# A change to a kernel

A Trainium2 kernel in raw Bass. Each change is traced through the code before it is run; then its result is given, and at the end why.

## The inputs

From the reference program:

~~~python
kernel_name = 'mk_macaron_d1_jaxref_r4_d4a4eb'
~~~

The reference program's inputs, by name, type and shape:

~~~text
L0_attn_x: float32 [2, 2048, 256]
L0_attn_norm_w: float32 [256]
L0_attn_W_in: float32 [1024, 256]
L0_attn_conv_w: float32 [512, 1, 4]
L0_attn_conv_b: float32 [512]
L0_attn_W_dt: float32 [512, 512]
L0_attn_b_dt: float32 [512]
L0_attn_W_B: float32 [16, 512]
L0_attn_W_C: float32 [16, 512]
L0_attn_A_log: float32 [512, 16]
L0_attn_D_param: float32 [512]
L0_attn_W_out: float32 [256, 512]
L0_attn_residual_scale: float32 []
L0_ffn_w1: float32 [1024, 256]
L0_ffn_b1: float32 [1024]
L0_ffn_w2: float32 [256, 1024]
L0_ffn_b2: float32 [256]
~~~

## The kernel

This version passes the check below. Parts that the changes do not touch are left out, as marked.

~~~python
import math
from collections import namedtuple
from contextlib import ExitStack
import concourse.bass as bass
from concourse import mybir
F32 = mybir.dt.float32
F32R = mybir.dt.float32r
ALU = mybir.AluOpType
ACT = mybir.ActivationFunctionType
AX = mybir.AxisListType
P = 128
B, L, D = 2, 2048, 256
E = 512
N = 16
H = 1024
TAPS = 4
KD, KE, KH = D // P, E // P, H // P
TT = 256
TILES = L // TT
G = B * TT // P
COLS = B * TT
S = 10
W = S + 1
ROWS = KE * B * N
# ... lines 25 to 38 left out
Pre = namedtuple("Pre", """sync gpsimd tensor scalar vector dt_u store_last stored order turn_of
    ring_done ring_read sg_out xc_out r_out u_out dt_out bc_out u_ready r_ready x1_ready t2_done t3_done conv_steps xc_ready
    zT_ready yT_ready dt_place""")
def pre_stage(nc, dram, w, areas, banks, sem):
    own, first, second, spare = areas
    RING, GF, XT = 4, 4, 3
    LAST = TILES - 1
# ... lines 46 to 56 left out
    yT = first.put("yT", [P, KD, COLS])
    x1 = first.put("x1", [P, G, D])
    r = spare.put("r", [P, G, D])
    zn = spare.put("zn", [P, G, D])
    xbuf = second.put("xbuf", [P, KE, B, TAPS - 1 + TT])
    cv = second.put("cv", [P, KE, COLS])
    win = second.put("win", [P, KD, 2 * E])
    zT = second.put("zT", [P, KD, COLS])
    wdt = second.put("wdt", [P, KE, E])
    sg = second.put("sg", [P, KE, COLS])
    xc = second.put("xc", [P, 2, KE, COLS])
    v = second.put("v", [P, KE, COLS])
    dt_place = second.offset
    dt = second.put("dt", [P, KE, COLS])
    u = second.put("u", [P, KE, COLS])
    bcs = second.put("bcs", [P, P])
    wbc = own.put("wbc", [P, KE, 2 * N])
    convw = own.put("convw", [P, KE, TAPS])
    convb = own.put("convb", [P, KE])
    bdt = own.put("bdt", [P, KE])
    normw = own.put("normw", [P, KD])
    dtbias = own.put("dtbias", [P, 1])
    warm = own.put("warm", [P, 1])
    vz, rz, s1, s2 = (own.put(f"ln2_{n}", [P, G]) for n in ("vz", "rz", "s1", "s2"))
    ln1 = Rows(own, sem, "ln1")
    ln2 = Rows(own, sem, "ln2")
    raw1 = sg[:].rearrange("p a c -> p (a c)").rearrange("p (k h) -> p k h", k=KD)
    raw2 = xc[:, 0].rearrange("p a (c d) -> p (a c) d", d=D)
    w1n = u[:].rearrange("p a (c d) -> p (a c) d", d=D)
    w2n = dt[:].rearrange("p a c -> p (a c)").rearrange("p (k h) -> p k h", k=KD)
    pad = cv
    raw1_in, raw2_in, w1n_in, w2n_in, b_in, p_in, padded = (
        sem(n) for n in ("raw1_in", "raw2_in", "w1n_in", "w2n_in", "b_in", "p_in", "padded"))
    filled, consts, set_up, pad_zero, halo_done = (
        sem(n) for n in ("filled", "consts", "set_up", "pad_zero", "halo_done"))
    signs, sums, means, warmed = (sem(n) for n in ("signs", "sums", "means", "warmed"))
    xn_ready, t1_done, hi_ready, lo_ready = (sem(n) for n in ("xn_ready", "t1_done", "hi_ready", "lo_ready"))
    ring_done, ring_read = sem("ring_done"), sem("ring_read")
    split_hi, split_lo = sem("split_hi"), sem("split_lo")
    dn_done, yT_ready, t2_done, x1_ready = (sem(n) for n in ("dn_done", "yT_ready", "t2_done", "x1_ready"))
    ln2_steps, rz_ready, r_ready, zn_ready = (sem(n) for n in ("ln2_steps", "rz_ready", "r_ready", "zn_ready"))
    vz_ready = sem("vz_ready")
    t3_done, zT_ready, conv_steps, xc_ready = (sem(n) for n in ("t3_done", "zT_ready", "conv_steps", "xc_ready"))
    th_ready, dt_ready, u_ready = sem("th_ready"), sem("dt_ready"), sem("u_ready")
    r_out, sg_out, bc_out, dt_out, u_out = (sem(n) for n in ("r_out", "sg_out", "bc_out", "dt_out", "u_out"))
    x_in = [sem(f"x_in{q}") for q in range(XT)]
    xc_out = [sem(f"xc_out{q}") for q in range(2)]
    order = [("up", i, m) for i in range(2) for m in range(KH)]
    for i in range(TILES):
        if i >= 1:
            order.append(("bc", i - 1, 0))
        order += [("x", i, m) for m in range(KE)]
        if i >= 1:
            order.append(("bt", i - 1, 0))
        if 1 <= i < LAST:
            order += [("up", i + 1, m) for m in range(KH)]
        order += [("gate", i, m) for m in range(KE)]
        order += [("dt", i, m) for m in range(KE)]
    order += [("bc", TILES - 1, 0), ("bt", TILES - 1, 0)]
    use = {what: n for n, what in enumerate(order)}
    CONV = KE * TAPS
    def steps(i):
        return bass.ds(i * TT, TT)
# ... lines 120 to 125 stand in the diff
        sp.wait_ge(u_ready, i + 1)
        store(sp, "u", u[:], u_out, i)
    def store_last(sp, k):
        name, tile, ready, done = ("dt", dt, dt_ready, dt_out) if k < KE else ("u", u, u_ready, u_out)
        c = k % KE
        sp.wait_ge(ready, LAST + 1)
        sp.dma_start(dram[name][:, c * B:(c + 1) * B, steps(LAST)],
# ... lines 133 to 143 stand in the diff
        dve.tensor_tensor(u[:], dt[:], xc[:, i % 2], ALU.mult).then_inc(u_ready, 1)
    def sync(sp, scan, post):
        def load_x(i, *batches):
            if i >= XT:
                sp.wait_ge(x1_ready, i - XT + 1)
            for b in batches:
                sp.dma_start(xt[i % XT][:, 2 * b:2 * b + 2, :],
                             dram["x"][b, steps(i), :].rearrange("(h p) d -> p h d", p=P)
                             ).then_inc(x_in[i % XT], 16)
        def store_r(i):
            sp.wait_ge(r_ready, G * (i + 1))
            for b in range(B):
                sp.dma_start(dram["r"][b, steps(i), :].rearrange("(h p) d -> p h d", p=P),
                             r[:, 2 * b:2 * b + 2, :]).then_inc(r_out, 16)
        def store_bc(i):
            sp.wait_ge(ring_read, use["bc", i, 0] + 1)
            for q in range(G):
                t = i * TT + q % 2 * P
                sp.dma_start(dram["bc"][:, q // 2, t:t + P], bcs[q * 2 * N:(q + 1) * 2 * N, :]).then_inc(bc_out, 16)
        load_x(0, 0)
        sp.dma_start(raw1[:, 0], dram["w1T"][0:P]).then_inc(raw1_in, 16)
        sp.dma_start(w1n[:, 0:4], dram["w1"][0:H // 2].rearrange("(m p) k -> p m k", p=P)).then_inc(w1n_in, 16)
        load_x(1, 0, 1)
        sp.dma_start(w.b1[:], dram["b1"]).then_inc(b_in, 16)
        sp.dma_start(raw2, dram["w2T"].rearrange("(k p) d -> p k d", p=P)).then_inc(raw2_in, 16)
        sp.dma_start(w.b2[:], dram["b2"]).then_inc(b_in, 16)
        sp.dma_start(w2n, dram["w2"].rearrange("(k p) h -> p k h", p=P)).then_inc(w2n_in, 16)
        for dst, src in ((win[:], dram["winT"].rearrange("(k p) m -> p k m", p=P)),
                         (convw[:], dram["convw"]), (convb[:], dram["convb"]),
                         (normw[:], dram["normw"]), (bdt[:], dram["bdt"]),
                         (wdt[:], dram["wdtT"].rearrange("(k p) m -> p k m", p=P)),
                         (wbc[:], dram["wbcT"].rearrange("(k p) m -> p k m", p=P))):
            sp.dma_start(dst, src).then_inc(p_in, 16)
        load_x(2, 0, 1)
        sp.wait_ge(pad_zero, 1)
        n = LP - L
        zero = pad[:].rearrange("p a c -> p (a c)")[:, 0:KE * B * n].rearrange("p (a c) -> p a c", c=n)
        sp.dma_start(dram["dt"][:, :, L:LP], zero).then_inc(padded, 16)
        sp.dma_start(dram["u"][:, :, L:LP], zero).then_inc(padded, 16)
        sp.dma_start(dram["bc"][:, :, L:LP], zero[0:2 * N, 0:B, :]).then_inc(padded, 16)
        for b in range(B):
            sp.dma_start(dram["ub"][b, L:L + S].rearrange("t v x -> (t v) x"),
                         pad[0:S * SPLITS].rearrange("p a c -> p (a c)")[:, 0:ROW]).then_inc(padded, 16)
        store_r(0)
        for i in range(TILES):
            if i + XT < TILES:
                load_x(i + XT, 0, 1)
            if i >= 1:
                store_bc(i - 1)
            if i in (6, 7):
                scan.load_piece(sp, i - 5)
                for half in range(2):
                    scan.store_piece(sp, i - 6, half)
            if i >= 2:
# ... lines 198 to 215 stand in the diff
                sp.wait_ge(padded, 80)
                scan.load_first(sp)
        store_bc(LAST)
    def gpsimd(pool, scan):
        pool.memset(w.ident[:], 0.0).then_inc(filled, 1)
        pool.memset(w.mhalf[:], -0.5).then_inc(filled, 1)
        pool.wait_ge(filled, 2)
        pool.affine_select(out=w.ident[:], in_=w.ident[:], compare_op=ALU.not_equal, fill=1.0,
                           base=0, pattern=[[-1, P]], channel_multiplier=1).then_inc(consts, 1)
        def rstd1(i):
            pool.wait_ge(ln1.var_ready, i + 1)
            if i >= 1:
                pool.wait_ge(xn_ready, G * i)
            pool.tensor_tensor(ln1.rs[:], ln1.ve[:], w.mhalf[:], ALU.pow).then_inc(ln1.rstd_ready, 1)
        def norm2(i):
            pool.wait_ge(vz_ready, i + 1)
            if i >= 1:
                pool.wait_ge(zn_ready, G * i)
            pool.tensor_tensor(rz[:], vz[:], w.mhalf[:], ALU.pow).then_inc(rz_ready, 1)
            if i >= 1:
                pool.wait_ge(ln2_steps, 2 * i)
            pool.tensor_tensor(ln2.rs[:], ln2.ve[:], w.mhalf[:], ALU.pow).then_inc(ln2.rstd_ready, 1)
            pool.wait_ge(ln2.rstd_ready, i + 1)
            if i >= 1:
                pool.wait_ge(r_out, 32 * i)
                pool.wait_ge(r_ready, G * i)
            pool.tensor_scalar(s1[:], ln2.rs[:], 1.0, None, ALU.add).then_inc(ln2_steps, 1)
            pool.tensor_tensor(s2[:], ln2.mv[:, :, 0], ln2.rs[:], ALU.mult).then_inc(ln2_steps, 1)
            pool.wait_ge(ln2_steps, 2 * i + 2)
            for k in range(G):
                pool.tensor_scalar(r[:, k, :], x1[:, k, :], s1[:, k:k + 1], s2[:, k:k + 1],
                                   ALU.mult, ALU.subtract).then_inc(r_ready, 1)
        rstd1(0)
        rstd1(1)
        norm2(0)
        for i in range(TILES):
            if i + 2 < TILES:
                rstd1(i + 2)
            if i >= 1:
                scan.spread_b(pool, i - 1, 0, 2)
            if i + 1 < TILES:
                norm2(i + 1)
            if i >= 1:
                scan.spread_b(pool, i - 1, 2, G)
    def tensor(pe, scan):
        def fill(what):
            n = use[what]
            if n >= RING:
                pe.wait_ge(ring_read, n - RING + 1)
            return psR[:, n % RING, :]
        def turn_xn(i):
            pe.wait_ge(xn_ready, G * (i + 1))
            for k in range(KD):
                for q in range(G):
                    mm = pe.transpose(psT[:, k, q * P:(q + 1) * P], xn[:, q, k * P:(k + 1) * P], w.ident[:])
                mm.then_inc(t1_done, 1)
        def up(i):
            pe.wait_ge(hi_ready, KD * (i + 1))
            pe.wait_ge(lo_ready, KD * (i + 1))
            for m in range(KH):
                out = fill(("up", i, m))
                for k in range(KD):
                    for half in range(2):
# ... lines 279 to 316 left out
        def project_dt(i, m0, m1):
            for m in range(m0, m1):
                out = fill(("dt", i, m))
                for k in range(KE):
                    mm = pe.matmul(out, wdt[:, k, m * P:(m + 1) * P], xc[:, i % 2, k, :],
                                   start=(k == 0), stop=(k == KE - 1))
                mm.then_inc(ring_done, 1)
        def project_last():
            for x in range(2):
                pe.wait_ge(xc_ready, 2 * LAST + x + 1)
                for m in range(KE):
                    out = fill(("dt", LAST, m)) if x == 0 else psR[:, use["dt", LAST, m] % RING, :]
                    for k in (2 * x, 2 * x + 1):
                        mm = pe.matmul(out, wdt[:, k, m * P:(m + 1) * P], xc[:, LAST % 2, k, :],
# ... lines 331 to 333 left out
        def project_bc(i):
            out = fill(("bc", i, 0))
            for k in range(KE):
                for q in range(G):
                    mm = pe.matmul(out[q * 2 * N:(q + 1) * 2 * N, 0:P], wbc[:, k, :],
                                   xc[:, i % 2, k, q * P:(q + 1) * P], start=(k == 0), stop=(k == KE - 1),
                                   tile_position=(0, q * 2 * N))
# ... lines 341 to 355 left out
        for i in range(TILES):
# ... lines 357 to 370 left out
            if i < LAST:
                pe.wait_ge(xc_ready, 2 * (i + 1))
# ... lines 373 to 381 left out
    def scalar(act, scan, post):
# ... lines 383 to 414 left out
        def silu_xc(i, *halves):
            for c in halves:
                act.wait_ge(conv_steps, CONV * i + (c + 1) * KE * TAPS // 2)
                if i >= 2 and c == 0:
                    act.wait_ge(xc_out[i % 2], 16 * (i // 2))
                    act.wait_ge(u_ready, i - 1)
                act.activation(xc[:, i % 2, 2 * c:2 * c + 2, :], cv[:, 2 * c:2 * c + 2, :],
                               ACT.Silu).then_inc(xc_ready, 1)
        def silu_gate(i):
            if i >= 1:
                act.wait_ge(sg_out, 16 * i)
            for m in range(KE):
                src = held(("gate", i, m))
                act.activation(sg[:, m, :], src, ACT.Silu).then_inc(ring_read, 1)
# ... lines 429 to 434 left out
        def tanh_v(i):
            act.wait_ge(ring_read, use["dt", i, KE - 1] + 1)
            act.activation(v[:], v[:], ACT.Tanh, scale=SHARP / (DT_HALF + 1e-8),
                           bias=dtbias[:]).then_inc(th_ready, 1)
# ... lines 439 to 446 left out
        def copy_bt(i):
            src = held(("bt", i, 0))
            if i == LAST:
                act.wait_ge(ring_read, use["bt", i, 0])
            scan.copy_bt(act, i, src[:, 0:P].rearrange("p (q n) -> p q n", n=2 * N)[:, :, 0:N], ring_read)
        act.dma_start(xt[0][:, 2:4, :], dram["x"][1, steps(0), :].rearrange("(h p) d -> p h d", p=P)
                      ).then_inc(x_in[0], 16)
        act.dma_start(raw1[:, 1], dram["w1T"][P:2 * P]).then_inc(raw1_in, 16)
        act.dma_start(w1n[:, 4:8], dram["w1"][H // 2:H].rearrange("(m p) k -> p m k", p=P)).then_inc(w1n_in, 16)
        act.wait_ge(raw1_in, 32)
        act.activation(w.s1[:], raw1, ACT.Sign).then_inc(signs, 1)
        act.wait_ge(set_up, 1)
        act.activation(warm[:], dtbias[:], ACT.Gelu).then_inc(warmed, 1)
        high_x(0)
        act.wait_ge(b_in, 32)
        act.wait_ge(means, 1)
        gelus(0, 0, 4)
        act.wait_ge(raw2_in, 16)
        act.activation(w.s2[:], raw2, ACT.Sign).then_inc(signs, 1)
        gelus(0, 4, KH)
        high_x(1)
        act.wait_ge(means, 3)
        scale_y(0, 0)
        scale_y(0, 1)
        gelus(1, 0, KH)
        act.wait_ge(p_in, 16 * 7)
        act.wait_ge(set_up, 1)
        for i in range(TILES):
            copy_z(i)
            if i == LAST:
                scan.tanhs(act, 0, 24, 30)
            if i in (6, 7):
                scan.high_piece(act, i - 6, psD[:, 0], 0, E)
            if i >= 1:
                copy_bc(i - 1)
            if i < LAST:
                copy_x(i, 0, KE)
                if i >= 1:
                    copy_bt(i - 1)
            else:
                for m in range(KE):
                    copy_x(i, m, m + 1)
                    if m < KE - 1:
                        scan.tanhs(act, 0, 30 + 2 * m, 32 + 2 * m)
                copy_bt(i - 1)
                scan.tanhs(act, 0, 36, 41)
            if 1 <= i < LAST:
                gelus(i + 1, 0, KH)
            if i + 2 < TILES:
                high_x(i + 2)
            if i < LAST:
                silu_xc(i, 0, 1)
                silu_gate(i)
                scale_y(i + 1, 0)
            else:
                silu_xc(i, 0)
                silu_gate(i)
                silu_xc(i, 1)
            if i >= 1:
                tanh_v(i - 1)
            if i < LAST:
                scale_y(i + 1, 1)
            if i == 4:
                scan.decay_rates(act)
                post.residual_scale(act)
            if i == LAST - 1:
# ... lines 513 to 527 stand in the diff
            if i >= 1:
                dve.wait_ge(t1_done, KD * i)
            for k in range(G):
                dve.tensor_scalar(xn[:, k, :], xt[i % XT][:, k, :], ln1.mv[:, k, 0:1], ln1.rs[:, k:k + 1],
                                  ALU.subtract, ALU.mult).then_inc(xn_ready, 1)
        def stats1(i):
            dve.wait_ge(x_in[i % XT], 32 * (i // XT + 1))
            if i >= 1:
                dve.wait_ge(xn_ready, G * i)
            ln1.on_dve(dve, xt[i % XT], i, 1e-5)
        def low_x(i):
            for k in range(KD):
                dve.wait_ge(hi_ready, KD * i + k + 1)
                dve.tensor_tensor(xT[:, 1, k, :], psT[:, k, :], xT[:, 0, k, :].bitcast(F32),
                                  ALU.subtract).then_inc(lo_ready, 1)
        def split_g(i, m0, m1):
            if i >= 1 and m0 == 0:
                dve.wait_ge(dn_done, KD * i)
            for m in range(m0, m1):
                dve.wait_ge(ring_read, use["up", i, m] + 1)
                dve.tensor_copy(g[:, 0, m, :], gf[:, m % GF, :]).then_inc(split_hi, 1)
                dve.wait_ge(split_hi, KH * i + m + 1)
                dve.tensor_tensor(g[:, 1, m, :], gf[:, m % GF, :], g[:, 0, m, :].bitcast(F32),
                                  ALU.subtract).then_inc(split_lo, 1)
        def residual(i):
            dve.wait_ge(t2_done, i + 1)
            if i >= 1:
                dve.wait_ge(r_ready, G * i)
                dve.wait_ge(zn_ready, G * i)
            dve.tensor_tensor(x1[:], psN[:], xt[i % XT][:], ALU.add).then_inc(x1_ready, 1)
            dve.wait_ge(x1_ready, i + 1)
            if i >= 1:
                dve.wait_ge(ln2_steps, 2 * i)
                dve.wait_ge(rz_ready, i)
            ln2.on_dve(dve, x1, i, 1e-5)
            dve.tensor_scalar(vz[:], ln2.mv[:, :, 1], 1.0 + 1e-6, 1e-6 * 1e-5, ALU.mult, ALU.add).then_inc(vz_ready, 1)
        def apply2(i):
            dve.wait_ge(rz_ready, i + 1)
            if i >= 1:
                dve.wait_ge(t3_done, KD * i)
            for k in range(G):
                dve.tensor_scalar(zn[:, k, :], x1[:, k, :], ln2.mv[:, k, 0:1], rz[:, k:k + 1],
                                  ALU.subtract, ALU.mult).then_inc(zn_ready, 1)
        def convolve(i, part):
            if i >= 1 and part == 0:
                dve.wait_ge(xc_ready, 2 * i)
            n = CONV * i + part * CONV // 2
            for c0 in (2 * part,):
                for tap in range(TAPS):
                    for c in (c0, c0 + 1):
                        if tap == 0:
                            dve.wait_ge(ring_read, use["x", i, c] + 1)
                        else:
                            dve.wait_ge(conv_steps, n - 1)
                        out = cv[:, c, :].rearrange("p (b t) -> p b t", b=B)
                        src = xbuf[:, c, :, tap:tap + TT]
                        if tap == 0:
                            dve.tensor_scalar(out, src, convw[:, c, 0:1], convb[:, c:c + 1],
                                              ALU.mult, ALU.add).then_inc(conv_steps, 1)
                        else:
                            dve.scalar_tensor_tensor(out=out, in0=src, scalar=convw[:, c, tap:tap + 1],
                                                     in1=out, op0=ALU.mult, op1=ALU.add
                                                     ).then_inc(conv_steps, 1)
# ... lines 591 to 602 left out
        dve.memset(dtbias[:], -DT_MID * SHARP / (DT_HALF + 1e-8)).then_inc(set_up, 1)
# ... lines 604 to 622 left out
        for i in range(TILES):
# ... lines 624 to 640 left out
            if i >= 1:
                dt_u(dve, i - 1)
# ... lines 643 to 649 left out
    return Pre(sync, gpsimd, tensor, scalar, vector, dt_u, store_last, stored, order, use,
               ring_done, ring_read, sg_out, xc_out, r_out, u_out, dt_out, bc_out, u_ready, r_ready, x1_ready, t2_done,
               t3_done, conv_steps, xc_ready, zT_ready, yT_ready, dt_place)
# ... lines 653 to 657 left out
NCH = KE * N
# ... lines 659 to 668 left out
ROW = E + N * W
LAST_EVEN = (UNITS - 6 - B) // (QB * B) - 2
assert LAST_EVEN % 2 == 0 and (NB - 1) % QB == 0
Scan = namedtuple("Scan", """sync gpsimd tensor scalar vector load_first load_units tanhs decay_rates decay_scale masks
    decay_ready y_out y_copied squares load_piece turn_piece high_piece low_piece store_piece ut_lo
# ... lines 674 to 696 left out
def scan_stage(nc, dram, w, areas, banks, sem, pre):
    own, first, second, spare = areas
    dtc = own.put("dtc", [P, 2, KE * B, DB * S])
    bc = [own.put(f"bc{q}", [P, B, N, S]) for q in range(RING)]
# ... lines 701 to 704 left out
    bt = own.put("bt", [P, G, N])
    bts = own.put("bts", [P, 2, G, N], F32R)
    spread = own.put("spread", [P, 2, 2, N, W], F32R)
# ... lines 708 to 716 left out
    b0 = own.put("b0", [P, B, N, 2])
# ... lines 718 to 726 left out
    EDGE = COLS - 2 * N * W
# ... lines 728 to 743 left out
    norm_ready, hc_ready, y_summed, y_copied = (sem(n) for n in ("norm_ready", "hc_ready", "y_summed", "y_copied"))
# ... lines 745 to 759 left out
    def relayout(sp, c):
        sp.wait_ge(pre.bc_out, 16 * G * (tile_of((c + 1) * CT) + 1))
        for b in range(B):
            sp.dma_start(
                dram["blk"][c * CB:(c + 1) * CB, b, :, :].rearrange("k n t -> n k t"),
                dram["bc"][N:2 * N, b, c * CT:(c + 1) * CT].rearrange("n (k t) -> n k t", t=S)
# ... lines 766 to 772 left out
    def load_bc(sp, j):
        sp.dma_start(bc[j % RING][:], dram["blk"][j:j + 1].rearrange("o b n t -> o (b n t)")
                     .broadcast_to([P, B * N * S])).then_inc(bc_in[j % RING], 16)
# ... lines 776 to 786 left out
    def load_first(sp):
# ... lines 788 to 792 left out
        for b in range(B):
            sp.dma_start(b0[:, b], dram["bc"][0:N, b:b + 1, 0:2].rearrange("n b t -> b n t")
                         .broadcast_to([P, N, 2])).then_inc(s_in, 16)
# ... lines 796 to 799 left out
    def load_units(sp):
        sp.wait_ge(ub_zero, URING)
        for m in range(URING):
            load_unit(sp, m)
# ... lines 804 to 859 left out
    def spread_b(pool, i, q0, q1):
# ... lines 861 to 870 left out
        for q in range(q0, q1):
            if G * i + q >= 2:
                pool.wait_ge(b_out[q % 2], 2 * 16 * ((G * i + q) // 2))
            pool.tensor_tensor(
                spread[:, q % 2], bts[:, :, q].bitcast(F32).unsqueeze(3).broadcast_to([P, 2, N, W]),
                mask[:, (i * TT // P + q % 2) % (S // 2)].unsqueeze(1).unsqueeze(1).broadcast_to([P, 2, N, W]),
# ... lines 877 to 904 left out
    def sync(sp, pre, post):
# ... lines 906 to 913 left out
        after = {piece_unit(k) // B: k for k in range(B, PIECES)}
# ... lines 915 to 922 left out
                y_at[x0 + QP if x0 in dt_at else x0] = c
        for j in range(NB):
            c, k = j // CB, j % CB
            dc, dk = chunk_of(j)
            if j in dt_at:
                sp.wait_ge(tanh_done, (dt_at[j][0] - 1) * NCH)
                load_dt(sp, dt_at[j][0], dt_at[j][1:])
            if 1 <= j <= 2 * KE:
                pre.store_last(sp, j - 1)
            if j in (6, 8, 10, 12):
                store_b(sp, TILES - 1, j // 2 - 3, j // 2 - 2)
            if k == 1 and c + 2 < CHUNKS:
                relayout(sp, c + 2)
            if j - QP in after and after[j - QP] < 2 * B:
                store_piece(sp, after[j - QP], 1)
            for m in ((j + 1) * B + URING - B, (j + 1) * B + URING - B + 1):
                if m < UNITS:
                    load_unit(sp, m)
            if j - QP in after and after[j - QP] >= 2 * B:
                store_piece(sp, after[j - QP], 1)
            if j - 3 in after:
                store_piece(sp, after[j - 3], 0)
            if j - 4 in after and after[j - 4] + 1 < PIECES:
                load_piece(sp, after[j - 4] + 1)
            if j + RING - 1 < NB:
                if (j + RING - 1) % CB == 0:
                    sp.wait_ge(blk_out, ((j + RING - 1) // CB + 1) * 32)
                if j > 0:
                    sp.wait_ge(hc_ready, j * B)
                load_bc(sp, j + RING - 1)
            if j in y_at:
                store_y(y_at[j], CQ)
            if dc == DCHUNKS - 1 and dk in (3, 5, 6, 8, 10, 11, 13, 14):
                sp.wait_ge(decay_ready, (j - 1) * B)
                post.fetch(sp, dk // 10, {3: "y", 5: "xc", 6: "sg", 8: "r", 10: "y", 11: "xc", 13: "sg", 14: "r"}[dk])
        last = (QUADS - 1) // CQ
        for c in range(len(y_at), last):
            store_y(c, CQ)
        store_y(last, QUADS - last * CQ)
    def gpsimd(pool):
        pool.memset(ones[:], 1.0 / CLAMP ** 2).then_inc(consts, 1)
        def norm(m):
            b = m % B
            if m >= B:
                pool.wait_ge(carry_ready, m - B + 1)
            pool.wait_ge(q_held, m + 1)
            pool.tensor_tensor(rc[:, b:b + 1], qs[:, b:b + 1], w.mhalf[:, 0:1], ALU.pow).then_inc(norm_ready, 1)
        def weigh(m):
            j, b = m // B, m % B
            pl, at = quad_of(j)
            if b == 0:
                pool.wait_ge(bc_in[j % RING], 16 * (j // RING + 1))
            for x in range(2):
                pool.wait_ge(h_ready[x], m + B + 1)
            if b == 0 and at == 0 and pl >= 2:
                pool.wait_ge(y_summed, pl - 1)
            pool.tensor_tensor(
                hc[:, pl % 2, :, at * S:(at + 1) * S]
                .rearrange("p (c b n) e -> p c b n e", c=KE, b=B)[:, :, b],
                state(m)[:, :, 0:S].rearrange("p (c n) e -> p c n e", c=KE),
                bc[j % RING][:, b].unsqueeze(1).broadcast_to([P, KE, N, S]),
                ALU.mult).then_inc(hc_ready, 1)
        norm(0)
# ... lines 986 to 992 stand in the diff
                norm(m + 1)
            if m >= 1:
                weigh(m - 1)
            if m in (8, 12, 16, 20):
                spread_b(pool, TILES - 1, m // 4 - 2, m // 4 - 1)
        weigh(UNITS - 1)
    def tensor(pe, post):
        def total(m):
            b = m % B
            pe.wait_ge(sq_ready, m + 1)
            if m >= 1:
                pe.wait_ge(q_held, m)
            pe.matmul(psQ[:, b:b + 1], ones[:], ss[:, b:b + 1], start=True, stop=True).then_inc(sum_ready, 1)
        def inputs(m):
            pe.wait_ge(ub_in[m % URING], 16 * (m // URING + 1))
            for c in range(KE):
                if m >= B and c % (KE // 2) == 0:
                    pe.wait_ge(h_ready[c // (KE // 2)], m + 1)
                mm = pe.matmul(psI[m % B][:, c * N * W:(c + 1) * N * W], ub[m % URING][:, c * P:(c + 1) * P],
                               ub[m % URING][:, E:], start=True, stop=True)
            mm.then_inc(inp_ready, 1)
        def readout(p, n0, n1):
            if n0 == 0:
                pe.wait_ge(hc_ready, (quad_start(p) + quad_blocks(p)) * B)
                if p == QUADS - 1:
                    pe.wait_ge(q_held, UNITS)
                elif y_before(p) >= 0:
                    pe.wait_ge(y_copied, y_before(p) + 1)
            wide = quad_blocks(p) * S
            for n in range(n0, n1):
                rhs = hc[:, p % 2].rearrange("p (c n) t -> p c n t", n=N)[:, :, n, 0:wide]
                mm = pe.matmul(banks[:, y_bank(p), 0:KE * B * wide], w.ident[:], rhs,
                               start=(n == 0), stop=(n == N - 1))
            if n1 == N:
                mm.then_inc(y_summed, 1)
        def keep_busy(times):
            for _ in range(times):
                pe.matmul(banks[:, 5, 0:KE * B * QB * S], w.ident[:], w.s1[:, 0, 0:KE * B * QB * S].bitcast(F32),
                          start=True, stop=True)
        pieces = {piece_unit(k): k for k in range(B, PIECES)}
        each = N // (QB * B)
        pe.wait_ge(consts, 1)
# ... lines 1035 to 1045 stand in the diff
                total(m + B)
                inputs(m + B)
            if m >= UNITS - 6:
                q, k = (m - UNITS + 6) // 2, (m - UNITS + 6) % 2 * (KE // 2)
                pe.wait_ge(ut_lo, halves(PIECES))
                pe.wait_ge(y_copied, LAST_EVEN + 1)
                post.project(pe, 0, q, k, k + KE // 2)
            if m == UNITS - 1:
                post.project(pe, 0, G - 1, 0, KE)
            p, part = (m - B) // (QB * B), (m - B) % (QB * B)
            if p >= 0:
                readout(p, part * each, (part + 1) * each)
            if m < QB * B + B:
                keep_busy(2 if m < B else 1)
            for x in range(2):
                if m - x in pieces:
                    turn_piece(pe, pieces[m - x], psT, x * KE // 2, (x + 1) * KE // 2)
            for c in range(KE):
                if m - 4 - c in pieces:
                    subtract_high(pe, pieces[m - 4 - c], psT, c)
        readout(QUADS - 1, 0, N)
    def decay_rates(act):
        act.wait_ge(a_in, 16)
        act.activation(a16[:], a16[:], ACT.Tanh, scale=SHARP / (A_HALF + 1e-8)).then_inc(a_steps, 1)
        act.wait_ge(a_steps, 1)
        act.activation(a16[:], a16[:], ACT.Exp, scale=A_HALF / SHARP).then_inc(a_steps, 1)
    def decay_scale(dve):
        dve.wait_ge(a_steps, 2)
        dve.tensor_scalar(a16[:], a16[:], -SHARP / (DTA_HALF + 1e-8), None, ALU.mult).then_inc(a_steps, 1)
    def tanhs(act, c, lo, hi):
        if lo == 0:
            act.wait_ge(dt_in[c % 2], 32 * (c // 2 + 1))
            if c == 0:
                act.wait_ge(a_steps, 3)
        for r in range(lo, hi):
            if c >= 1 and r // GR < blocks_of(c - 1):
                act.wait_ge(decay_ready, (first_of(c - 1) + r // GR + 1) * B)
            k = r // N
            act.activation(
                tanh_rows(c, r),
                dtc[:, c % 2, k * B:(k + 1) * B, 0:blocks_of(c) * S].rearrange("p b (k e) -> p k b e", e=S),
                ACT.Tanh, scale=a16[:, r:r + 1]).then_inc(tanh_done, 1)
    def squares(act, m):
        b = m % B
        for x in range(2):
            act.wait_ge(h_ready[x], m + 1)
        if m >= B:
            act.wait_ge(sum_ready, m - B + 1)
        act.activation(sq[:, b, :], state(m - B)[:, :, S], ACT.Square,
                       accum_out=ss[:, b:b + 1]).then_inc(sq_ready, 1)
    def scalar(act, pre, post):
        def decays(m):
            j, b = m // B, m % B
            c, k = chunk_of(j)
            if k == 0 and b == 0:
                act.wait_ge(tanh_done, (c + 1) * NCH)
            if m >= DRING:
                act.wait_ge(h_ready[1], m - DRING + B + 1)
            act.activation(
                decay[:, m % DRING].rearrange("p (g i e) -> p g i e", g=DB, e=W)[:, :, :, 1:],
                tanh_block(j, b), ACT.Exp, scale=DTA_HALF / SHARP).then_inc(decay_ready, 1)
        def copy_y(p):
            wide = quad_blocks(p) * S
# ... lines 1109 to 1129 left out
            spare = FB * GR + m - 1
            if c == 0 and FB * GR <= spare < NCH:
                half.append(spare)
            return c + 1, half, due
        pieces = {piece_unit(k): k for k in range(B, PIECES)}
        for m in range(AHEAD):
            decays(m)
        for m in range(UNITS):
            c, rows, due = rows_at(m)
            if m == 1:
                act.wait_ge(pre.r_out, 32 * TILES)
            if m + B < UNITS:
                squares(act, m + B)
            for r in rows:
                tanhs(act, c, r, r + 1)
            for n in due:
                if n < UNITS:
                    decays(n)
            p, late = divmod(m - QB * B - B, QB * B)
            if p >= 0 and late == (1 if p <= LAST_EVEN else 0):
                copy_y(p)
            if m - UNITS + 16 in (0, 3, 6, 9):
                post.scale_xc(act, (m - UNITS + 16) // 3)
            for x in range(2):
                if m - 2 - x in pieces:
                    high_piece(act, pieces[m - 2 - x], psT, x * E // 2, (x + 1) * E // 2)
                if m - 8 - x in pieces:
                    copy_low(act, pieces[m - 8 - x], psT, x * E // 2, (x + 1) * E // 2)
        for p in range(QUADS - 2, QUADS):
            copy_y(p)
    def vector(dve, pre, post):
        def clamp(m):
            b = m % B
            dve.wait_ge(sum_ready, m + 1)
            dve.tensor_scalar(qs[:, b:b + 1], psQ[:, b:b + 1], 3.0e38, 1.0, ALU.min, ALU.max).then_inc(q_held, 1)
        def carry(m):
            b = m % B
            dve.wait_ge(norm_ready, m + 1)
            dve.wait_ge(inp_ready, m + 1)
            dve.tensor_scalar(inp(m)[:, :, 0], state(m - B)[:, :, S], rc[:, b:b + 1], None, ALU.mult
                              ).then_inc(carry_ready, 1)
        def scan(m, x):
            if x == 0:
                dve.wait_ge(decay_ready, m + 1)
                if m >= 2 * B:
                    dve.wait_ge(hc_ready, m - 2 * B + 1)
                dve.wait_ge(carry_ready, m + 1)
            half = slice(x * HR * W, (x + 1) * HR * W)
            dve.tensor_tensor_scan(state(m).rearrange("p r e -> p (r e)")[:, half], decay[:, m % DRING, half],
                                   psI[m % B][:, half], 0.0, ALU.mult, ALU.add).then_inc(h_ready[x], 1)
        dve.wait_ge(pre.xc_ready, 2 * TILES)
        dve.wait_ge(pre.zT_ready, KD * TILES)
        dve.wait_ge(pre.yT_ready, KD * TILES)
        dve.wait_ge(pre.ring_done, pre.turn_of["gate", TILES - 1, KE - 1] + 1)
        dve.memset(decay[:].rearrange("p q (r e) -> p (q r) e", e=W)[:, :, 0], 0.0).then_inc(zeroed, 1)
        dve.wait_ge(s_in, 48)
        for b in range(B):
            for x in range(2):
                kh = slice(x * KE // 2, (x + 1) * KE // 2)
                dve.tensor_tensor(
                    state(b - B)[:, x * HR:(x + 1) * HR, S].rearrange("p (c n) -> p c n", n=N),
                    u0[:, :, 0].rearrange("p (c b) -> p b c", b=B)[:, b, kh].unsqueeze(2)
                    .broadcast_to([P, KE // 2, N]),
# ... lines 1193 to 1201 stand in the diff
            if B <= m + 1 < UNITS:
                clamp(m + 1)
            scan(m, 1)
            k = m - UNITS + 15
            if k in (0, 3, 6, 9):
                post.skip_first(dve, k // 3)
            if k in (1, 4, 7, 10):
                post.gate_first(dve, k // 3)
    return Scan(sync, gpsimd, tensor, scalar, vector, load_first, load_units, tanhs, decay_rates, decay_scale, masks,
                decay_ready, y_out, y_copied, squares, load_piece, turn_piece, high_piece, low_piece,
                store_piece, ut_lo, spread_b, store_b, copy_bt, b_split, clear_units)
Post = namedtuple("Post", """sync gpsimd tensor scalar vector load_params fetch project residual_scale residual_steps
    scale_xc skip_first gate_first""")
def post_stage(nc, dram, out, w, areas, banks, sem, pre, scan):
    own, first, second, spare = areas
    GF, MID, LAST = 4, 6, TILES - 1
    psT, psX, psM, psD = banks[:, 0:2], banks[:, 2:4].rearrange("p k (h d) -> p (k h) d", d=D), banks[:, 4:6], banks[:, 6:8]
    dpar = own.put("dpar", [P, KE])
    rscale = own.put("rscale", [P, 1])
    ln = Rows(own, sem, "q_ln")
    ys, xc, sg, r = [], [], [], []
    for q in range(2):
        ys.append(first.put(f"q_ys{q}", [P, KE, COLS]))
        xc.append(first.put(f"q_xc{q}", [P, KE, COLS]))
        sg.append(first.put(f"q_sg{q}", [P, KE, COLS]))
        r.append(first.put(f"q_r{q}", [P, G, D]))
        if q == 0:
            wout = first.put("wout", [P, KE, D])
    x2 = first.put("q_x2", [P, 2, G, D])
    xn = first.put("q_xn", [P, G, D])
    xT = first.put("q_xT", [P, 2, KD, COLS], F32R)
    g = second.put("q_g", [P, 2, KH, COLS], F32R)
    gf = second.put("q_gf", [P, GF, COLS])
    yT = second.put("q_yT", [P, KD, COLS])
    res = second.put("q_res", [P, 2, G, D])
    par_in, w_in, scale_steps, scaled = sem("par_in"), sem("w_in"), sem("scale_steps"), sem("scaled")
    y_in, xc_in, sg_in, r_in = ([sem(f"{n}{q}") for q in range(2)] for n in ("y_in", "xc_in", "sg_in", "r_in"))
    skipped, gated, proj_done, x2_ready = (sem(n) for n in ("skipped", "gated", "proj_done", "x2_ready"))
    xn_ready, t1_done, hi_ready, lo_ready = (sem(f"q_{n}") for n in ("xn_ready", "t1_done", "hi_ready", "lo_ready"))
    up_done, gelu_done, split_hi, split_lo = (sem(f"q_{n}") for n in ("up_done", "gelu_done", "split_hi", "split_lo"))
    dn_done, yT_ready, t2_done, res_ready = (sem(f"q_{n}") for n in ("dn_done", "yT_ready", "t2_done", "res_ready"))
    stored = [sem(f"stored{q}") for q in range(2)]
    def steps(i):
        return bass.ds(i * TT, TT)
    def load_params(sp):
        sp.dma_start(dpar[:], dram["dpar"]).then_inc(par_in, 16)
        sp.dma_start(rscale[:], dram["rscale"].broadcast_to([P, 1])).then_inc(par_in, 16)
    def fetch(sp, i, what):
        def load(name, tile, done):
            sp.dma_start(tile[i % 2][:].rearrange("p a (b t) -> p (a b) t", b=B),
                         dram[name][:, :, steps(i)]).then_inc(done[i % 2], 16)
        if what == "y":
            if i >= 2:
                sp.wait_ge(proj_done, i - 1)
            chunk = quad_of(((i + 1) * TT - 1) // S)[0] // CQ
            for q in range(2):
                sp.wait_ge(scan.y_out[q], 16 * (chunk // 2 + (q <= chunk % 2)))
            load("y", ys, y_in)
        if what == "xc":
            sp.wait_ge(pre.xc_out[i % 2], 16 * (i // 2 + 1))
            load("xc", xc, xc_in)
        if what == "sg":
            sp.wait_ge(pre.sg_out, 16 * (i + 1))
# ... lines 1265 to 1275 left out
    def sync(sp):
        def store(i):
            for b in range(B):
                sp.wait_ge(res_ready, i + 1 + (b if i == LAST else 0))
                sp.dma_start(out[b, steps(i), :].rearrange("(h p) d -> p h d", p=P),
                             res[:, i % 2, 2 * b:2 * b + 2, :]).then_inc(stored[i % 2], 16)
        for i in range(TILES):
            if i + 2 < TILES:
                for what in ("y", "xc", "sg", "r"):
                    fetch(sp, i + 2, what)
            if i >= 1:
                store(i - 1)
        store(TILES - 1)
# ... lines 1289 to 1407 left out
    def skip(dve, i, k):
# ... lines 1409 to 1411 left out
        dve.scalar_tensor_tensor(out=ys[i % 2][:, k, :], in0=xc[i % 2][:, k, :],
# ... lines 1413 to 1419 left out
    def scale_xc(act, k):
# ... lines 1421 to 1426 left out
        act.activation(banks[:, 3], xc[0][:, k, :], ACT.Copy, scale=dpar[:, k:k + 1]).then_inc(scaled, 1)
# ... lines 1428 to 1544 left out
def build(nc, dram, out):
# ... lines 1546 to 1550 left out
    dram["xc"] = scratch("xc", (P, KE * B, L))
    dram["sg"] = scratch("sg", (P, KE * B, L))
    dram["y"] = scratch("y", (P, KE * B, LP))
    dram["bc"] = scratch("bc", (2 * N, B, LP))
    dram["blk"] = scratch("blk", (CHUNKS * CB, B, N, S))
# ... lines 1556 to 1567 left out
        pre = pre_stage(nc, dram, w, areas(), banks, sem)
        scan = scan_stage(nc, dram, w, areas(), banks, sem, pre)
# ... lines 1570 to 1628 left out
~~~

## The check

Each version is built for the chip and then run in the instruction-level simulator with its race detector on. The run must end, and the outputs must be finite and agree with the reference within bounds. A version can fail by a data race, a semaphore race, a deadlock, NaN or inf, wrong values, a read of memory that it has not written, or a refusal by the build. The simulator fills memory that was never written with NaN and refuses most reads of bytes that still belong to an earlier tile. The race detector takes semaphore waits and drains, with what follows from them, as order. Queue order serves between TensorE's matmuls and transposes, except in the row-tile case below; on another engine it does not order a compute instruction's write after an earlier compute instruction's read, whatever the distance. It also counts as data races, when nothing orders them, two engines on one PSUM bank and 32-partition quadrant, reads included; two matmuls from different row tiles of one tiling mode into one bank and quadrant; and two Pool instructions in which different Q7 cores both read or both write the same 16 partitions, the cores being counted from each operand's start partition. A wait on an engine's compute instruction covers its earlier compute instructions. Most reads of SBUF or PSUM bytes last written under another tensor's name are refused, padding included.

## Change 1, to the kernel above

~~~diff
--- before.py
+++ after.py
@@ -120,6 +120,9 @@
     def store(sp, name, tile, done, i):
         sp.dma_start(dram[name][:, :, steps(i)],
                      tile.rearrange("p a (b t) -> p (a b) t", b=B)).then_inc(done, 16)
+    def store_xc(sp, i):
+        sp.wait_ge(xc_ready, 2 * (i + 1))
+        store(sp, "xc", xc[:, i % 2], xc_out[i % 2], i)
     def store_dt_u(sp, i):
         sp.wait_ge(dt_ready, i + 1)
         store(sp, "dt", dt[:], dt_out, i)
@@ -133,11 +136,12 @@
                      tile[:, c, :].rearrange("p (b t) -> p b t", b=B)).then_inc(done, 16)
     def stored(i):
         return 16 * (i + 1) if i < LAST else 16 * (LAST + KE)
-    def dt_u(dve, i):
+    def dt_u(dve, i, between=lambda: None):
         dve.wait_ge(th_ready, i + 1)
         if i >= 1:
             dve.wait_ge(dt_out, 16 * i)
         dve.tensor_scalar(dt[:], v[:], DT_HALF / SHARP, DT_MID, ALU.mult, ALU.add).then_inc(dt_ready, 1)
+        between()
         dve.wait_ge(dt_ready, i + 1)
         if i >= 1:
             dve.wait_ge(u_out, 16 * i)
@@ -198,18 +202,21 @@
                 scan.store_b(sp, i - 2, 2, G)
             if i >= 1:
                 scan.store_b(sp, i - 1, 0, 2)
-            sp.wait_ge(xc_ready, 2 * (i + 1))
-            store(sp, "xc", xc[:, i % 2], xc_out[i % 2], i)
+            if i == LAST:
+                scan.load_units(sp)
+            else:
+                store_xc(sp, i)
             sp.wait_ge(ring_read, use["gate", i, KE - 1] + 1)
             store(sp, "sg", sg[:], sg_out, i)
             if i >= 1:
                 store_dt_u(sp, i - 1)
+            if i == LAST:
+                store_xc(sp, i)
             if i == 4:
                 scan.load_piece(sp, 0)
             if i < LAST:
                 store_r(i + 1)
             else:
-                scan.load_units(sp)
                 scan.store_b(sp, LAST - 1, 2, G)
             if i == 3:
                 post.load_params(sp)
@@ -513,15 +520,18 @@
                 scan.tanhs(act, 0, 0, 24)
             if i < LAST:
                 softplus(i, 0, KE)
-        scan.tanhs(act, 0, 41, 52)
-        scan.squares(act, 0)
-        scan.squares(act, 1)
+            if i == LAST - 1:
+                act.wait_ge(warmed, 1)
+                act.activation(warm[:], dtbias[:], ACT.Silu).then_inc(warmed, 1)
+        scan.tanhs(act, 0, 41, 55)
         softplus(LAST, 0, KE)
         tanh_v(LAST)
         copy_bc(LAST)
-        scan.tanhs(act, 0, 52, 54)
+        scan.squares(act, 0)
+        scan.squares(act, 1)
+        scan.tanhs(act, 0, 55, 57)
         copy_bt(LAST)
-        scan.tanhs(act, 0, 54, KE * N)
+        scan.tanhs(act, 0, 57, KE * N)
     def vector(dve, scan, post):
         def apply1(i):
             dve.wait_ge(ln1.rstd_ready, i + 1)
@@ -986,7 +996,8 @@
         norm(1)
         pool.wait_ge(pre.ring_read, len(pre.order))
         pool.wait_ge(pre.sg_out, 16 * TILES)
-        pool.wait_ge(pre.xc_out[0], 16 * TILES // 2)
+        for q in range(2):
+            pool.wait_ge(pre.xc_out[q], 16 * TILES // 2)
         pool.wait_ge(pre.u_ready, TILES - 1)
         for m in range(UNITS):
             if B <= m + 1 < UNITS:
@@ -1035,11 +1046,11 @@
         pe.wait_ge(pre.zT_ready, KD * TILES)
         pe.wait_ge(pre.yT_ready, KD * TILES)
         pe.wait_ge(ut_lo, B)
-        inputs(0)
-        inputs(1)
         pe.wait_ge(pre.ring_read, len(pre.order))
         for m in range(B):
             total(m)
+        inputs(0)
+        inputs(1)
         keep_busy(5)
         for m in range(UNITS):
             if m + B < UNITS:
@@ -1193,9 +1204,10 @@
                     b0[:, b, :, 0].unsqueeze(1).broadcast_to([P, KE // 2, N]),
                     ALU.mult).then_inc(h_ready[x], 1)
         dve.wait_ge(zeroed, 1)
-        pre.dt_u(dve, TILES - 1)
-        clamp(0)
-        clamp(1)
+        def clamps():
+            clamp(0)
+            clamp(1)
+        pre.dt_u(dve, TILES - 1, clamps)
         for m in range(UNITS):
             carry(m)
             scan(m, 0)
~~~

### Trace

1. Hunks in order.
 - `store_xc` is a new helper: wait `xc_ready`, store `xc[:, i % 2]`, increment `xc_out[i % 2]`.
 - `dt_u` gains a callback between the `dt` write and the wait on `dt_ready`.
 - SP at `i == LAST` (7): `load_units` comes first, then the sg store, `store_dt_u(6)`, and the xc store last.
 - ACT: a second `warm` activation at i = 6. `squares(0)` and `squares(1)` now follow `softplus`, `tanh_v` and `copy_bc`. The tanh splits become 41–55, 55–57 and 57–64.
 - Pool in the scan stage waits for both `xc_out` semaphores at 64.
 - PE: `total(0..1)` now precedes `inputs(0..1)`.
 - DVE: `clamp(0)` and `clamp(1)` sit inside the last `dt_u`.

2. `store_xc` for i = 0..6. The wait `2 * (i + 1)` and the store are the old two lines in the old place. For i = 7 the wait is 16, and the target is `xc_out[1]`, fourth increment, value 64. The counts are unchanged: `xc_out[0]` from tiles 0, 2, 4, 6 and `xc_out[1]` from 1, 3, 5, 7, each 4 × 16 = 64 = `16 * TILES // 2`. The Pool constants match.

3. Who may overwrite `xc[1]` before the later store has read it? `silu_xc(7)` is its last pre-stage writer, and it precedes the store by `xc_ready >= 16`. The DVE reads `xc[1]` in the last `dt_u`; two readers do no harm. Among scan-stage writers, Pool's `hc` is guarded by pre-stage output semaphores. Formerly only `xc_out[0]` and `sg_out` were waited for, with the tile 7 xc store issued before the sg store. Now it is issued after, so `sg_out` at 128 says nothing about it. The added loop waits for `xc_out[1] >= 64` before the first `weigh`. DMA completion counts of 16 per transfer mean that all the data has moved, as the Trainium skill's page on DMA bandwidth and descriptors states. This closes Pool's writes. The addresses of the other scan tensors are left out. The decay memset ran before the last `dt_u` read `xc[1]`, so decay cannot lie there. State slots for `b - B` are likewise written before that read.

4. Can Pool's new wait close a cycle? `xc_out[1] = 64` needs SP past `load_units`, the sg store and `store_dt_u(6)`.
 - sg needs `ring_read` at the last gate, from ACT `silu_gate(7)`, whose own wait is `sg_out >= 112`, from tile 6.
 - `store_dt_u(6)` needs `dt_ready` and `u_ready` at 7. DVE `dt_u(6)` waits for `dt_out` and `u_out` at 96, whose stores SP issued at i = 6.
 - None of these needs scan-stage Pool work. The pre-stage Pool loop ends before it, with its `spread_b(6, ...)`.

5. `load_units` earlier on SP. It waits `ub_zero >= URING`, then loads the first units. Its body shows no wait on sg or dt; `load_unit` and `clear_units` are left out. Does a unit need data stored after the new place? Units 0..URING-1 are the first blocks of 10 steps, so tile 0 rows. The first piece stores (`store_piece(i - 6, half)`) stand at the top of i = 6 and i = 7, and `store_b(6, 0, 2)` stands just before. Nothing moved from before `load_units` to after it feeds the `ub` DRAM tensor: only sg, dt, u and xc stores did. Might `ub_zero` need one of those? No printed DVE, ACT or Pool line in the tile 7 trip waits for a tile 7 sg store or a tile 6 dt or u store; the clearing site itself is unseen.

6. `warm`: `act.wait_ge(warmed, 1)` orders the second write after the first Gelu; the increment then makes 2. All increments come from ACT, serially, and the only printed wait asks for 1. `dtbias` was covered by `act.wait_ge(set_up, 1)` earlier on ACT. Silu reads SBUF and writes SBUF `[P, 1]`; legal.

7. ACT tail order: tanhs 41–54, softplus(7), `tanh_v(7)`, `copy_bc(7)`, squares 0 and 1, tanhs 55–56, `copy_bt(7)`, tanhs 57–63. Rows run 0..24, 24..30, 30..36 in pairs, 36..41, 41..55, 55..57, 57..64, with none missing, so `tanh_done` still reaches `NCH` = 64. Rows 52–54 move ahead of `softplus(7)`, and 54–56 ahead of `copy_bt`. They read `dtc` slot 0, guarded by `dt_in` at lo = 0. Their target beside `v` is left out, yet rows 0..51 of chunk 0 were already written at that stage.

8. Cycle test over squares and clamps. `squares(0)` waits `h_ready[x] >= 1`, set by the DVE initial-state products, which precede `dt_u(7)`. `dt_u(7)` waits `th_ready >= 8`, from `tanh_v(7)`, which ACT reaches before squares. DVE then writes `dt` and waits `sum_ready >= 1` in `clamp(0)`. PE `total(0)` needs `ring_read` full, so `copy_bt(7)`, and `sq_ready >= 1`. ACT reaches both without anything DVE does after `dt`. PE `total(1)` waits `q_held >= 1`, which is `clamp(0)`; `clamp(1)` waits `sum_ready >= 2`, then `u` is written. The chain is acyclic. The internals of `scan.copy_bt` are partly left out, but `u(7)` feeds only `store_last`, which waits `u_ready >= 8`.

9. Delay of `u(7)`: its wait `u_out >= 112` remains, and `dve.wait_ge(dt_ready, 8)` still precedes the read of `dt`. The `dt` store may start while clamps run; both read only. Could Pool write over `xc[1]` before `u` reads it? `weigh(0)` waits `h_ready[0] >= 3`, from `scan(0, 0)`, which DVE issues after `u`; a wait on it covers earlier DVE instructions. ACT's first scan-stage wait for `tanh_done` has no bearing on this.

10. PSUM with totals first. Question: after `total(1)`, `inputs(0)` no longer precedes the clamps, so can PE write `psI` while `clamp(1)` reads `psQ`? If they share a bank, that is a conflict. The bank map is left out, but the steady loop issues `total(m + B)` and then `inputs(m + B)`. `inputs(m + 2)` waits for its `ub_in` and for `h_ready >= m + 3`, from `scan(m, x)`, and `clamp(m + 2)` comes later on DVE, after `scan(m + 1, 0)`. Those two were already unordered in a version the detector accepts, so `psQ` lies outside the `psI` banks. `keep_busy` writes bank 5 after `total(1)` as before.

11. `inputs(0)` after the `ring_read` wait only adds order against ring readers. `ub_in[0] >= 16` comes from `load_units`. `carry(0)` waits `inp_ready >= 1` and `norm_ready >= 1`; Pool `norm(0)` precedes its long waits and needs `q_held >= 1`. All are reachable. Each matmul into `psI` is single, start and stop, so group order does not matter.

12. Weighing: no fault follows from the printed lines. The riskiest access is Pool's `hc` write against the delayed store of `xc[1]`, closed by `pool.wait_ge(pre.xc_out[q], 16 * TILES // 2)`. The residual risk lies in unseen placements and in the earlier `ub_zero` wait. The forecast is that the version passes.

Verdict before the run: it passes the check (chance of passing: 80 in 100).

### Result

The version passed the check. It also gave the right result on a Trainium2 chip.

## Why change 1 passed

A near version failed with a data race:

~~~text
RaceCondition: Single-core race (core 0)
WRITE(hc_126) without proper synchronization with prior op READ(xc_74) that updates xc_out1 to 64, but this WRITE only waited on xc_out1 >= 48. The prior op is SDMA packets on HWDGE queue of SP (qSPDynamicHW) engines 0,1,2,3,4,5,6,7,8,9,10,11,12,13,14,15 (#186 on engine 0).
Prior Instruction I-457 :  SP DMACopy wait:S[xc_ready]>=16 out=[dt.float32@scratch_xc_set+1792:[[2048, 1024], [1, 1], [1, 256]]] in=[dt.float32@xc_74_set+2048:[[4096, 128], [256, 8], [1, 256]]] queue=qSPDynamicHW mode=Copy oob_is_err=True cce_op=AluOpType.bypass single_packet=False ant_dge_precooked=False  update:S[xc_out1]+=16
[cut]
~~~

From that version to this one:

~~~diff
--- before.py
+++ after.py
@@ -997,5 +997,6 @@
         pool.wait_ge(pre.ring_read, len(pre.order))
         pool.wait_ge(pre.sg_out, 16 * TILES)
-        pool.wait_ge(pre.xc_out[0], 16 * TILES // 2)
+        for q in range(2):
+            pool.wait_ge(pre.xc_out[q], 16 * TILES // 2)
         pool.wait_ge(pre.u_ready, TILES - 1)
         for m in range(UNITS):
~~~

The change lets SP issue the last `xc` store after the `sg` store and `store_dt_u`. That store reads `xc[:, 1]` for tile 7 and brings `xc_out[1]` to 64. Pool later writes `hc` over those bytes.

Before the change the `xc` store was issued ahead of the `sg` store on the same SP queue, so `pool.wait_ge(pre.sg_out, 16 * TILES)` likely covered it. The Trainium skill's DMA page says the semaphore write lands only after earlier writes of that SDMA engine. In the new order `sg_out` at 128 says nothing about the `xc` read.

The loop over `q` with `pool.wait_ge(pre.xc_out[q], 16 * TILES // 2)` waits for 64 on both semaphores before the first `weigh`.

Of the two `xc_out` semaphores, Pool in the near version waited only on `xc_out[0]`. Its message names `WRITE(hc_126)` against `READ(xc_74)`, whose DMA updates `xc_out1` to 64, while the write had only `xc_out1 >= 48`. That 48 fits ACT's `act.wait_ge(xc_out[i % 2], 16 * (i // 2))` at i = 7, reached indirectly, which covers tiles 1, 3 and 5 only.

The deciding rule comes from the check and the message: an engine's write over bytes that an SP DMA reads needs that DMA's full completion count, unless the full count of a store issued after it on the same queue covers it. The skill page agrees.

The trace in hindsight. The forecast was right. Step 3 decided it: it asked who overwrites `xc[1]` after the delayed store, saw that `sg_out` no longer covers it, and closed it with the wait for 64. Step 2's recount holds: four stores of 16 on each semaphore. Tanh rows, `h_ready` and clamp counts also hold on recounting. One phrase in step 9 is false as written: it says of the `dt` store and the clamps that "both read only", but `clamp` writes `qs`. No printed operand of the clamps is `dt`, so the step's conclusion stands.

Step 3 took the place of `hc` as a likely guess; the message confirms the overlap. Step 5 rested on left-out bodies for `ub_zero` and `load_unit`, with URING unprinted; step 7 on the left-out placement of the tanh rows; step 10 inferred the bank map from the steady loop. The pass settles these doubts for this version in the simulator, and the chip run gave the right result.

To carry over. To carry over: when a DMA store is moved later on its queue, list every later compute instruction that writes its source bytes and check that each waits for that store's own full count, or for that of a store still issued after it on the same queue and the same SDMA engines, not for another store that only used to be issued after it.
